# A change to a kernel

A Trainium2 kernel in Tile. Each change is traced through the code before it is run; then its result is given, and at the end why.

## The reference

~~~python
import numpy as np
import jax
import jax.numpy as jnp
def _softmax(x, axis=-1):
    return jax.nn.softmax(x, axis=axis)
def _gelu(x):
    return jax.nn.gelu(x, approximate=True)
def _silu(x):
    return jax.nn.silu(x)
def _sigmoid(x):
    return jax.nn.sigmoid(x)
def _layernorm(x, axis=-1, eps=1e-5):
    m = jnp.mean(x, axis=axis, keepdims=True)
    v = jnp.var(x, axis=axis, keepdims=True)
    return (x - m) / jnp.sqrt(v + eps)
def _scatter_add(tgt, idx, src, axis=0):
    return tgt.at[idx].add(src)
def _segment_sum(src, seg, n):
    return jax.ops.segment_sum(src, seg, n)
kernel_name = 'mk_adj_resnorm_d2_adj_512_050c91'
def setup_inputs(seed: int = 0):
    np.random.seed(seed)
    _w = jnp.asarray
    def _rec_inputs():
        import jax
        import jax.numpy as jnp
        _gk = jax.random.key(seed)
        x = -0.0002928 + 1 * jax.random.normal(jax.random.fold_in(_gk, 1), (3327, 512), jnp.float32)
        _a = jax.random.bernoulli(jax.random.fold_in(_gk, 2), 0.00961827, (3327, 3327))
        _af = _a.astype(jnp.float32)
        adj = _af
        return x, adj
    x, adj = _rec_inputs()
    def _L0_gnn_setup():
        import jax, jax.numpy as jnp
        import numpy as np
        N = 8192
        D = 512
        L = 2
        NEG_SLOPE = 0.01
        def _gat_layer(x, W, adj):
            proj = x @ W
            Wh, Ws = jnp.split(proj, 2, axis=-1)
            scores = Wh @ Ws.T
            a = jax.nn.softmax(scores, axis=-1) * adj
            out = a @ Wh
            out = out + x
            return jax.nn.leaky_relu(out, NEG_SLOPE)
        key = jax.random.key(seed)
        k1, k2, k3 = jax.random.split(key, 3)
        inputs = jax.random.normal(k1, (N, D), dtype=jnp.float32)
        adj = jax.random.randint(k2, (N, N), 0, 2).astype(jnp.float32)
        W_stack = jax.random.normal(k3, (L, D, 2 * D), dtype=jnp.float32) * (1.0 / np.sqrt(D))
        return {'inputs': inputs, 'adj': adj, 'W_stack': W_stack}
    _L0_gnn_all = _L0_gnn_setup()
    _L0_gnn_in = {k: v for k, v in _L0_gnn_all.items() if k in ('W_stack', )}
    del _L0_gnn_all
    def _L1_gnn_setup():
        import jax, jax.numpy as jnp
        import numpy as np
        def _bin_sign(v):
            return jnp.sign(v)
        def _bin_sign_z(v):
            return jnp.maximum(jnp.sign(v), 0.0)
        key = jax.random.key(seed)
        k1, k2, k3 = jax.random.split(key, 3)
        N, D_IN, D_OUT = (8192, 512, 512)
        x = jax.random.normal(k1, (N, D_IN), dtype=jnp.float32)
        support = jax.random.uniform(k2, (N, N), dtype=jnp.float32)
        weight = jax.random.normal(k3, (D_OUT, D_IN), dtype=jnp.float32)
        return {'x': x, 'support': support, 'weight': weight}
    _L1_gnn_all = _L1_gnn_setup()
    _L1_gnn_in = {k: v for k, v in _L1_gnn_all.items() if k in ('weight', )}
    del _L1_gnn_all
    return {
        "x": x,
        "adj": adj,
        "L0_gnn_W_stack": _L0_gnn_in["W_stack"],
        "L1_gnn_weight": _L1_gnn_in["weight"],
    }
def reference(x, adj, L0_gnn_W_stack, L1_gnn_weight):
    import jax
    import jax.numpy as jnp
    def _L0_gnn_ref(inputs, adj, W_stack):
        import jax, jax.numpy as jnp
        import numpy as np
        N = 8192
        D = 512
        L = 2
        NEG_SLOPE = 0.01
        def _gat_layer(x, W, adj):
            proj = x @ W
            Wh, Ws = jnp.split(proj, 2, axis=-1)
            scores = Wh @ Ws.T
            a = jax.nn.softmax(scores, axis=-1) * adj
            out = a @ Wh
            out = out + x
            return jax.nn.leaky_relu(out, NEG_SLOPE)
        x = inputs
        for l in range(W_stack.shape[0]):
            x = _gat_layer(x, W_stack[l], adj)
        return x
    def _L1_gnn_ref(x, support, weight):
        import jax, jax.numpy as jnp
        import numpy as np
        def _bin_sign(v):
            return jnp.sign(v)
        def _bin_sign_z(v):
            return jnp.maximum(jnp.sign(v), 0.0)
        bw = _bin_sign(weight)
        ba = _bin_sign_z(x)
        xw = ba @ bw.T
        out = support @ xw
        return jax.nn.relu(out)
    x = _layernorm(x + _L0_gnn_ref(x, adj, L0_gnn_W_stack), axis=-1)
    x = _layernorm(x + _L1_gnn_ref(x, adj, L1_gnn_weight), axis=-1)
    return x
_drawn_inputs = setup_inputs
def setup_inputs(seed=0):
    import zlib
    import numpy as np
    out = dict(_drawn_inputs(seed))
    spreads = {}
    factors = {}
    for name, (base, spread) in spreads.items():
        noise = np.random.default_rng([zlib.crc32(name.encode()), seed]).standard_normal(out[name].shape)
        drawn = base * np.exp(spread * noise) if base else spread * noise
        out[name] = jnp.asarray(drawn.astype(out[name].dtype))
    for name, factor in factors.items():
        out[name] = (out[name] * factor).astype(out[name].dtype)
    return out
~~~

## The kernel

This version passes the check below. Parts that the changes do not touch are left out, as marked.

~~~python
from contextlib import ExitStack
import concourse.bass as bass
import concourse.tile as tile
from concourse import mybir
from concourse.bass import ts
from concourse.masks import make_identity
from concourse._compat import with_exitstack
F32 = mybir.dt.float32
F16 = mybir.dt.float16
F8 = mybir.dt.float8e4
BF16 = mybir.dt.bfloat16
I32 = mybir.dt.int32
# ... lines 13 to 16 left out
P = 128
# ... lines 18 to 20 left out
HW = CW // 2
# ... lines 22 to 47 left out
):
    nc = tc.nc
    N, D = x.shape
    L = w_stack.shape[0]
# ... lines 52 to 69 left out
    keep = ctx.enter_context(tc.tile_pool(name="keep", bufs=1))
    ring = ctx.enter_context(tc.tile_pool(name="ring", bufs=2))
    ops = ctx.enter_context(tc.tile_pool(name="ops", bufs=2))
    small = ctx.enter_context(tc.tile_pool(name="small", bufs=4))
    ps_ch = ctx.enter_context(tc.tile_pool(name="ps_ch", bufs=3, space=PSUM))
    ps_acc = ctx.enter_context(tc.tile_pool(name="ps_acc", bufs=4, space=PSUM))
    ps_tr = ctx.enter_context(tc.tile_pool(name="ps_tr", bufs=1, space=PSUM))
    LOOK = 2 * NQ + 5
    SBUFS = LOOK + 4
    def slot(shape, dtype, name):
        return ring.tile(shape, dtype, tag="s", bufs=SBUFS, name=name)
# ... lines 81 to 101 left out
    deg = keep.tile([P, NQ, HW], F8, name="deg")
    nc.vector.memset(deg.rearrange("p g i -> p (g i)").bitcast(F32), 0.0)
    dull = keep.tile([P, 2 * HW], F8, name="dull")
# ... lines 105 to 112 left out
    adj_d = tc.dram_tile([NQ, P, NQ, 2, HW], F8, name="adj_d")
# ... lines 114 to 182 left out
    def left_sums(a11, a12, a21, a22, s1, s2, s3, s4, eng=nc.vector):
        return sums_by(
            eng, (s1, a21, a22, ALU.add), (s2, s1, a11, ALU.subtract),
            (s3, a11, a21, ALU.subtract), (s4, a12, s2, ALU.subtract),
# ... lines 187 to 194 left out
        for w, _ in todo:
# ... lines 196 to 205 left out
        at = [
            ((i + 0.5) / len(part), n, do) if callable(do) else (do[0], n, do[1])
            for n, part in enumerate(lists) for i, do in enumerate(part)
        ]
        for _, _, do in sorted(at, key=lambda e: e[:2]):
# ... lines 211 to 235 left out
        at = {n: held[n // 4][:, n % 4] for n in range(6)}
# ... lines 237 to 317 left out
    def sums_w(l):
        wsum_of[l] = ops.tile([P, 4, 2, HD], F32, tag="gb", bufs=1, name=f"wsum_{l}")
# ... lines 320 to 340 left out
    def project(l, pre):
# ... lines 342 to 356 left out
        def transpose_first(lane, pair):
            pool, tag = lane
            if pair == 0:
                xTs[0] = pre.tile([P, KD, CW], F32, tag="xT", bufs=2, name=f"xT_{l}_0")
# ... lines 361 to 369 left out
        def transpose_x_begin(c):
            xTs[c] = pre.tile([P, KD, CW], F32, tag="xT", bufs=2, name=f"xT_{l}_{c}")
# ... lines 372 to 379 left out
        wa = pre.tile([P, KD, D], F32, tag="wa", bufs=1, name=f"wa_{l}")
# ... lines 381 to 395 left out
        m = pre.tile([P, KD, D], F32, tag="m", bufs=1, name=f"m_{l}")
        if l == 0:
            m_of[l] = [m[:, 0:2], m[:, 2:4]]
        msum = pre.tile([P, 4, 2, HD], F32, tag="msum", bufs=1, name=f"msum_{l}")
# ... lines 400 to 565 left out
    def attention(l, att):
# ... lines 567 to 574 left out
        ga = ops.tile([P, 7, 2, HW], F32, tag="ga", bufs=1, name=f"ga_{l}")
        gb = ops.tile([P, 5, 2, HW], F32, tag="gb", bufs=1, name=f"gb_{l}")
# ... lines 577 to 629 left out
        def quad_scores(c, i):
            mine = halves_of(c)
            w = len(mine) * P
            for q in (2 * i, 2 * i + 1):
                for g in mine:
                    sc[g, q] = slot([P, 2, HW], F32, f"s_{l}_{g}_{q}")
            lo, hi = mine[0], mine[-1]
# ... lines 637 to 642 left out
            def fresh(n):
                at[n] = att.tile([P, w], F32, tag=n, bufs=1, name=f"q{n}_{l}_{c}_{i}")
# ... lines 645 to 673 left out
            for r, b, name in (
                (11, "P", "c10"), (8, "Q", "c21"), (23, "P", "c11"), (14, "Q", "c31"),
                (22, "Q", "u2"), (1, "P", "c30"), (25, "Q", "u3"), (20, "R", "c01"),
                (4, "P", "c20"), (13, "R", "c00"),
            ):
                got.append((place[r] + 0.03, lambda b=b, name=name: keep_as(b, name)))
            for r, b, name, other in (
                (16, "R", "c10", "c10"), (12, "P", "c31", "c31"), (9, "R", "c11", "c11"),
                (21, "Q", "c10", "c10"), (7, "P", "c00", "c00"), (24, "S", "u3", "u3"),
                (6, "P", "c01", "c01"), (5, "Q", "c01", "c01"), (15, "S", "c20", "c20"),
                (18, "P", "c21", "c21"), (2, "Q", "c11", "c11"), (10, "T", "c21", "c21"),
                (17, "V", "c30", "c30"), (0, "T", "c31", "c31"),
            ):
                got.append((
                    place[r] + 0.082, lambda name=name, b=b, other=other: out(name, b, other)
                ))
            got += [
                (place[21] + 0.09, lambda: seed("Q", "u2")),
                (place[6] + 0.09, lambda: more("c30")),
                (4.2, lambda: more("c00")),
            ]
            tops = [(g, q) for q in (2 * i, 2 * i + 1) for g in mine]
            for n, (g, q) in enumerate(tops):
                place_ = ((4.79, 5.49, 5.79, 6.49) if i < NQ // 2 - 1 else (4.35, 4.79, 5.35, 5.79))[n]
                got.append((place_, lambda g=g, q=q: maximum(g, q)))
            for at_, do in got:
                k = int(at_ // 1)
                early.setdefault(v + k, []).append((at_ - k, do))
        def maximum(i, q):
            t = sc[i, q]
            if q == NQ - 1 and pad:
                nc.vector.tensor_scalar(
                    t[:, 1], t[:, 1], there[:, 0:1], there[:, 1:2], ALU.mult, ALU.add
                )
            if q == 1:
                top[i] = att.tile([P, 2, HW], F32, tag=f"top{i % 2}", bufs=1,
                                  name=f"top_{l}_{i}")
                nc.vector.tensor_tensor(top[i], sc[i, 0], t, ALU.max)
            elif q > 1:
                nc.vector.tensor_tensor(top[i], top[i], t, ALU.max)
        def scores(c, q, s):
            if dense(c) and q // 2 in quads:
                if (q % 2, s) == (0, 0):
                    quad_scores(c, q // 2)
                return []
            mine = halves_of(c)
            if s == 0:
                for i in mine:
                    sc[i, q] = slot([P, 2, HW], F32, f"s_{l}_{i}_{q}")
            w = len(mine) * P
            lo, hi = sc[mine[0], q][:, :, :w], sc[mine[-1], q][:, :, HW - w :]
            c11, c21, c12, c22 = lo[:, 0], lo[:, 1], hi[:, 0], hi[:, 1]
            def copied(name, bank):
                ch[name] = att.tile([P, w], F32, tag=name, bufs=1, name=f"{name}_{l}_{c}_{q}")
                nc.scalar.copy(ch[name], ch[bank])
            def z1():
                product(c, q, "Z", A11, B11, True)
                ch["X"] = ps_ch.tile([P, w], F32, tag="ch", name=f"pX_{l}_{c}_{q}")
                nc.scalar.copy(ch["X"], ch["Z"])
            def y5():
                product(c, q, "Y", S1, T1, True)
                copied("p5", "Y")
            def z6():
                product(c, q, "Z", S2, T2, False)
                copied("u2", "Z")
            def y3():
                product(c, q, "Y", S4, B22, False)
            def add12():
                nc.vector.tensor_tensor(c12, ch["Y"], ch["u2"], ALU.add)
            def z7():
                product(c, q, "Z", S3, T3, False)
            def add22():
                nc.vector.tensor_tensor(c22, ch["Z"], ch["p5"], ALU.add)
            def x2():
                product(c, q, "X", A12, B21, False)
                nc.scalar.copy(c11, ch["X"])
            def z4():
                product(c, q, "Z", A22, T4, False)
                nc.scalar.copy(c21, ch["Z"])
            if s == 1:
# ... lines 754 to 760 stand in the diff
                    for i, plan in zip(mine, plans):
                        for (n, at), do in zip(plan, column_max(i)):
                            early.setdefault(v + n, []).append((at, do))
            if s == 0:
                return [(0.06, z1), (0.31, y5), (0.56, z6), (0.81, y3), (0.94, add12)]
            return [
                (0.02, z7), (0.15, add22), (0.35, x2), (0.68, z4),
            ] + [(0.62, lambda i=i: maximum(i, q)) for i in mine[1:]]
        def column_max(g):
            w = HW // B
            part = small.tile([P, w], F32, tag="mxq", bufs=1, name=f"mxq_{l}_{g}")
            quad = small.tile([P, P // B, w], F32, tag="mx4", bufs=1, name=f"mx4_{l}_{g}")
            whole = small.tile([P, w], F32, tag="mx", bufs=1, name=f"mx_{l}_{g}")
            t = top[g]
            folded, turned = t[:, 0], t[:, 1]
            copy = nc.vector.tensor_copy if g < 1 else nc.scalar.copy
            def offsets():
                off[g] = att.tile([P, HW], F32, tag="off", bufs=1, name=f"off_{l}_{g}")
                return off[g]
            def fold():
                nonlocal folded
                if g % 2:
                    folded = att.tile([P, HW], F32, tag="fold", bufs=1, name=f"fold_{l}_{g}")
                nc.vector.tensor_tensor(folded, t[:, 0], t[:, 1], ALU.max)
            def turn():
                nonlocal turned
                if g % 2:
                    turned = offsets()
                nc.vector.transpose(turned, folded)
                nc.vector.reduce_max(
                    part, turned.rearrange("p (r u) -> p r u", u=B), axis=AX.X
                )
            def across():
                for a in range(P // B):
                    copy(quad[:B, a], part[ts(a, B)])
                nc.vector.reduce_max(
                    whole[:B], quad[:B].rearrange("p a r -> p r a"), axis=AX.X
                )
            def along():
                for a in range(1, P // B):
                    copy(whole[ts(a, B)], whole[:B])
            def back():
                to = off[g] if g % 2 else offsets()
                nc.vector.transpose(
                    to.rearrange("p (r u) -> p r u", u=B),
                    whole.unsqueeze(2).to_broadcast([P, w, B]),
                )
                if half_cols(g)[1] < HW:
                    nc.vector.memset(to[:, half_cols(g)[1] :], -FAR)
            return fold, turn, across, along, back
        def load_adj(g, q):
            i0, n = half_cols(g)
            at = att.tile([P, 2, HW], F32, tag="adj", bufs=4, name=f"adj_{l}_{g}_{q}")
            adj[g, q] = at
            def some(j, m, w=HW):
                k = j * N + i0
                if k + m * N <= N * N:
                    return adjT.rearrange("j i -> (j i)")[k : k + m * N].rearrange(
                        "(j i) -> j i", i=N
                    )[:, :w]
                return adjT[j : j + m, i0 : i0 + w]
            j1, j2 = 2 * q * P, (2 * q + 1) * P
            r = rows(2 * q + 1)
            if r == P:
                nc.sync.dma_start(
                    out=at, in_=some(j1, 2 * P).rearrange("(a p) i -> p a i", p=P)
                )
                return
            nc.sync.dma_start(out=at[:, 0], in_=some(j1, P))
            cut = r - r % 16
            nc.sync.dma_start(out=at[:cut, 1], in_=some(j2, cut))
            nc.sync.dma_start(out=at[cut : r - 1, 1], in_=some(j2 + cut, r - 1 - cut))
            nc.sync.dma_start(out=at[r - 1 : r, 1, :n], in_=some(j2 + r - 1, 1, n))
            if n < HW:
                nc.sync.dma_start(out=at[r - 1 : r, 1, n:], in_=some(j2 + r - 2, 1)[:, n:])
            nc.sync.dma_start(out=at[r:, 1], in_=some(j2, P - r))
        def spread(g):
            nc.scalar.copy(beside[l][:, 0], off[g])
        def shift(g, q):
            s = sc[g, q]
            at = beside[l][:, 0:1]
            nc.vector.tensor_tensor(s, s, at.to_broadcast([P, 2, HW]), ALU.subtract)
        def exponential(g, q):
            if q == 0:
                total[g] = att.tile([P, 2, HW], F32, tag="total", name=f"total_{l}_{g}")
                nc.scalar.activation(total[g], sc[g, q], AF.Exp)
            nc.scalar.activation(sc[g, q], sc[g, q], AF.Exp)
        def running(g, q):
            if q > 0:
                nc.vector.tensor_tensor(total[g], total[g], sc[g, q], ALU.add)
        def masked(g, q):
            s = sc[g, q]
            nc.vector.tensor_tensor(s, s, adj[g, q], ALU.mult)
# ... lines 854 to 860 stand in the diff
            for a in range(2):
                nc.gpsimd.tensor_tensor(deg[:, g], deg[:, g], adj[g, q][:, a], ALU.add, saturate=False)
        def keep_blocks(g, q):
            nc.gpsimd.dma_start(out=adj_d[g][:, q], in_=adj.pop((g, q, "b")))
        def exact(g, q):
            at = adj.pop((g, q))
            i = g * NQ + q
            at = at.rearrange("p a i -> p (a i)")
            nc.vector.scalar_tensor_tensor(
                dull, at, 0.0, at, ALU.is_gt, ALU.not_equal, accum_out=cnt[:, i : i + 1],
                saturate=False,
            )
        def sums(g, q, s):
            t = att.tile([P, 3, P], F32, tag="as", bufs=3, name=f"as_{l}_{g}_{q}")
            a11, a21, a12, a22 = s[:, 0, :P], s[:, 0, P:], s[:, 1, :P], s[:, 1, P:]
            s2, s3, s4 = (t[:, i] for i in range(3))
            nc.gpsimd.tensor_tensor(s3, a11, a21, ALU.subtract)
            nc.gpsimd.tensor_tensor(a21, a21, a22, ALU.add)
            nc.gpsimd.tensor_tensor(s2, a21, a11, ALU.subtract)
            nc.gpsimd.tensor_tensor(s4, a12, s2, ALU.subtract)
            asum[g, q] = a11, a12, s2, s3, a21, s4, a22
        def load_ws(g, q):
            t = att.tile([P, 4, HD], F32, tag="ws", bufs=WS, name=f"ws_{l}_{g}_{q}")
            nc.sync.dma_start(out=t, in_=ws_d[l][q])
            ws[g, q] = t
        def values(g, q):
            sc.pop((g, q))
            a = asum.pop((g, q))
            t = ws.pop((g, q))
            w = wh[q]
            b = w[:, 0], w[:, 1], t[:, 1], t[:, 2], t[:, 0], w[:, 2], t[:, 3]
            if q == 0:
                acc[g] = [
                    ps_acc.tile([P, 2, HD], F32, tag="acc", name=f"acc_{l}_{g}_{i}")
                    for i in range(4)
                ]
            def one(i):
                nc.tensor.matmul(
                    acc[g][i // 2][:, i % 2], a[i], b[i],
                    start=(q == 0 and i % 2 == 0), stop=(q == NQ - 1), skip_group_check=True,
                )
            got = [((i + 0.5) / 7, lambda i=i: one(i)) for i in range(7)]
            if q == NQ - 1:
                got += [
                    (at, lambda i=i: take_out(g, i))
                    for i, at in ((1, 0.34), (3, 0.59), (5, 0.91), (6, 1.06))
                ]
            return got
        def take_out(g, i):
            def s(name):
                out_[name] = att.tile([P, HD], F32, tag=f"o{name}", bufs=1,
                                      name=f"o{name}_{l}_{g}")
                return out_[name]
            if i == 1:
                out_[g] = [
                    ring.tile([P, D], F32, tag="h", name=f"h_{l}_{t}") for t in half_tiles(g)
                ]
            lo, hi = (out_.get(g) or (None, None))
            if i == 1:
                nc.scalar.copy(s("p1"), acc[g][0][:, 0])
                nc.vector.tensor_tensor(lo[:, :HD], acc[g][0][:, 1], out_["p1"], ALU.add)
            elif i == 3:
                nc.vector.tensor_tensor(s("u2"), acc[g][1][:, 0], out_["p1"], ALU.add)
                nc.vector.tensor_tensor(s("u3"), acc[g][1][:, 1], out_["u2"], ALU.add)
            elif i == 5:
                c12 = lo[:, HD:]
                nc.vector.tensor_tensor(c12, acc[g][2][:, 0], out_["u2"], ALU.add)
                nc.vector.tensor_tensor(hi[:, HD:], acc[g][2][:, 0], out_["u3"], ALU.add)
                nc.vector.tensor_tensor(c12, acc[g][2][:, 1], c12, ALU.add)
            elif i == 6:
                nc.vector.tensor_tensor(hi[:, :HD], acc[g][3][:, 0], out_["u3"], ALU.add)
        def finish(g):
            sm = total[g][:, 0]
            nc.gpsimd.tensor_tensor(sm, sm, total[g][:, 1], ALU.add)
            pz = beside[l][:, 1].rearrange("p (i r) -> p i r", i=2)
            rz = small.tile([P, 2], F32, tag="rz", name=f"rz_{l}_{g}")
            hs = out_.pop(g)
            mine = half_tiles(g)
            held = {}
            def norm():
# ... lines 941 to 944 left out
            def fetch(i):
                t = mine[i]
# ... lines 947 to 951 left out
            def scaled(i):
                r = rows(mine[i])
# ... lines 954 to 957 left out
            def leaky(i):
                hh = hs[i]
                r = rows(mine[i])
# ... lines 961 to 963 left out
            def stored(i):
                t, hh = mine[i], hs[i]
# ... lines 966 to 975 left out
            def statistics(i):
                t, hh = mine[i], hs[i]
# ... lines 978 to 981 left out
            def signs(i):
                t, hh = mine[i], hs[i]
                r = rows(t)
                top_ = att.tile([P, HD], F16, tag="op1", bufs=1, name=f"ba_{t}")
# ... lines 986 to 988 left out
                if g < SOON:
                    to = att.tile([P, HD], F16, tag="ou2", bufs=1, name=f"pk_{t}")
# ... lines 991 to 1041 left out
                early.setdefault(n1 - 4 + n, []).append((0.95, lambda n=n: load_h(n)))
        else:
            end = len(ahead) - LOOK
            parts = []
            for i in range(2 * KD):
                h, t = divmod(i, KD)
                early[end - 22 + 2 * i] = [(0.9, lambda h=h, t=t: load_w_laid(l + 1, h, t))]
                early.setdefault(end - 6 + i, []).append(
                    (0.75, lambda h=h, t=t: turn_w(l + 1, h, t))
                )
            def begin_m():
                m_of[l + 1] = [
                    ops.tile([P, 2, D], F32, tag="xs", name=f"m{e}_{l + 1}") for e in range(2)
                ]
            early[end + 3] = [(0.9, lambda: load_w(l + 1, 0))]
            n = len(steps) - end - 3
            early[end + 2] = [(0.2, begin_m)]
            for i, do in enumerate(product_m(l + 1, ch_lane)):
                early.setdefault(end + 3 + i * n // (KD * KD), []).append(
                    (0.3 + 0.4 * (i % 2), do)
                )
            early.setdefault(end + 7, []).append((0.6, lambda: parts.extend(sums_w(l + 1))))
            def turn_first(a):
                if a == 0:
                    x_first[l + 1] = ops.tile(
                        [P, KD, CW], F32, tag="ga", bufs=1, name=f"xT_{l + 1}_0"
                    )
                turn_x(x_first[l + 1], a, laid.pop(0))
            def load_first(a):
                laid.append(slot([P, P // B, P], F32, f"xr_{l + 1}_{a}"))
                load_laid(nc.sync, laid[-1], x1_d[ts(a, P), :], P)
            def keys_of_first(a):
                of, todo = key_sums(l + 1, a, a, x_first[l + 1])
                run(todo)
                keys_first[l + 1, a] = of, []
            laid, n = [], len(steps)
            for a in range(CT):
                early.setdefault(n - 9 + a, []).append((0.9, lambda a=a: load_first(a)))
                early.setdefault(n - 4 + a // 2, []).append((0.45, lambda a=a: turn_first(a)))
            for a in range(CT // 2):
                early.setdefault(n - 2, []).append((0.6 + a / 10, lambda a=a: keys_of_first(a)))
            for i in range(4):
                early.setdefault(end + 7 + i, []).append((0.65, lambda: parts.pop(0)()))
        first = NQ * (NQ - 3) - 4
        mine = [i for i, e in enumerate(steps) if e[1] % L == l]
        late = [i for i in mine if i >= first][::-1]
        alone = list(range(11 - LOOK, -2, 2))
        room = [i for i, e in enumerate(steps[:first]) if e[1] % L != l and 3 <= e[1] < 10]
        places = alone + [
            room[n * len(room) // (len(late) - len(alone))] for n in range(len(late) - len(alone))
        ]
        blocks = {i: steps[i] for i in mine if i < first}
        blocks.update({i: steps[j] for i, j in zip(places, late)})
        later, after = [], []
        for v in range(-LOOK - 4, len(steps)):
            u = v + LOOK
            if 0 <= v + WS - 1 < len(steps):
                load_ws(*steps[v + WS - 1])
            if 0 <= v + 4 < len(steps):
                load_adj(*steps[v + 4])
            if v + 4 in blocks and (v + 4 < 0 or blocks[v + 4] != steps[v + 4]):
                load_adj(*blocks[v + 4])
            if 0 <= u + 2 < len(ahead):
                c, q, h = ahead[u + 2]
                if h == 0:
                    load_xs(c, q)
            if u == -4:
                load_gs(0, 0, 7)
            c, i = divmod(u, 2 * NQ)
            if 0 <= c < NC - 1 and 22 <= i < 25:
                load_gs(c + 1, 2 * i - 44, 1 if i == 24 else 2)
            if dense(c) and i == 0 and quads:
                for n, at, do in query_sums(c):
                    early.setdefault(v + n, []).append((at, do))
            work, after = after, []
            if 0 <= c < NC - 1 and i == 2 * NQ - 1:
                work += [
                    (at, lambda c=c, n=n: load_gs(c + 1, n)) for n, at in ((5, 0.43), (6, 0.8))
                ]
            if 0 <= v + 3 < len(steps):
# ... lines 1122 to 1134 stand in the diff
                    (0.6, lambda: narrow(*of)), (0.61, lambda: degrees(*of)),
                    (0.66, lambda: exact(*of)),
                ]
                after.append((0.5, lambda of=of: keep_blocks(*of)))
            if later and (last or v + 2 not in blocks or len(later) > 5 - v % NQ // 2):
                work += [(0.8, later.pop(0))]
            if 0 <= u < len(ahead):
                work += scores(*ahead[u])
            if v >= 0:
                work += values(*steps[v])
            work += early.get(v, [])
            for _, do in sorted(work, key=lambda e: e[0]):
                do()
            if v >= 0 and steps[v][1] == NQ - 1:
                later += finish(steps[v][0])
            if last:
                load_products(v)
        if not last:
            for do in later:
                do()
            return
        some = part(1, 0, EARLY) + part(2, 0, EARLY)
        for n, do in enumerate(later):
            do()
            for e in some[20 * n : 20 * n + 20]:
                aggregate(*e)
        finale(att)
    JL = 4
    NS = -(-NQ // JL)
    SOON = NQ - 3
    EARLY = NQ - 1
    pk, ah, po, whole = {}, {}, {}, {}
    def packed(t):
        return pk[t // 4][:, t % 4]
    def load_products(v):
        n = v - NQ * SOON - NQ
        if n == -1:
            for j in (5, 6):
                pk[j] = slot([P, 4, HD], F16, f"pk_{j}")
            if rows(NT - 1) < P:
                nc.gpsimd.memset(packed(NT - 1), 0.0)
        if 0 <= n < SOON:
            if n % 2 == 0:
                pk[n // 2] = pk.get(n // 2) or slot([P, 4, HD], F16, f"pk_{n // 2}")
            a = n % 2 * 2
            nc.sync.dma_start(
                out=pk[n // 2][:, a : a + 2], in_=pk_d[:, 2 * n : 2 * n + 2]
            )
        n = v - NQ * (NQ - 2) - 5
        if 0 <= n < NS:
            load_aggregate(0, n)
        n = v - NQ * NQ + 3 * NS
        if 0 <= n < 3 * NS:
            load_aggregate(1 + n // NS, n % NS)
    def part(g, lo, hi):
        if g == NQ - 1:
            return [(g, p, a, e) for e in range(2) for p in range(lo, hi) for a in range(2)]
        return [(g, p, a, e) for p in range(lo, hi) for a in range(2) for e in range(2)]
    def load_aggregate(g, s):
        n = min(JL, NQ - s * JL)
        t = slot([P, JL, 2, HW], F8, f"ahl_{g}_{s}")
        nc.sync.dma_start(out=t[:, :n], in_=adj_d[g][:, s * JL : s * JL + n])
        for p in range(n):
            ah[g, s * JL + p] = t[:, p]
    def aggregate(g, p, a, e):
        if (p, a, e) == (0, 0, 0):
            pool, tag = tr_lane if g % 4 == 3 else ch_lane
            if g == NQ - 1:
                po[g] = [pool.tile([P, HW], F32, tag=tag, name=f"agg_{g}_{k}") for k in range(2)]
            else:
                whole[g] = pool.tile([P, 2, HW], F32, tag=tag, name=f"agg_{g}")
                po[g] = [whole[g][:, 0], whole[g][:, 1]]
        begin = (p, a) == (0, 0) and (e == 0 or g == NQ - 1)
        nc.tensor.matmul(
            po[g][e], packed(2 * p + a)[:, ts(e, P)], ah[g, p][:, a],
            start=begin, stop=(p, a) == (NQ - 1, 1), skip_group_check=True,
        )
    r_of, h_of, pw, out_of, late = {}, {}, {}, {}, {}
    def constants(lo, hi):
        if lo == 0:
            late["nmr"] = small.tile([P, NT], F32, tag="nmr", bufs=1, name="nmr")
            late["near"] = small.tile([P, 1], F32, tag="near", bufs=1, name="near")
# ... lines 1217 to 1232 left out
    def checks_of():
        def exact_all():
            late["bad"] = small.tile([P, 2], F32, tag="bad", bufs=1, name="bad")
# ... lines 1236 to 1249 left out
        def across():
            flag = small.tile([1, 1], F32, tag="flag", bufs=1, name="flag")
            late["flag"] = small.tile([1, 1], I32, tag="flag_i", bufs=1, name="flag_i")
# ... lines 1253 to 1258 left out
    def finale(att):
# ... lines 1260 to 1328 left out
        work = [(3.6, lambda: cut(2)), (3.72, lambda: part_two(2))]
        for g in range(3, NQ):
            todo = part(g, 0, NQ)
            work += [
# ... lines 1333 to 1335 left out
            if g + 1 < NQ:
                work += [
                    (g + s / NS, lambda g=g, s=s: load_aggregate(g + 1, s)) for s in range(NS)
                ]
            if g < g0:
                work += [(g + 1.0, lambda g=g: cut(g)), (g + 1.06, lambda g=g: part_two(g))]
        for t in range(NT):
            at = first + gap * t
            at = {NT - 6: NQ - 1.46, NT - 4: NQ - 0.52, NT - 3: NQ - 0.38}.get(t, at)
            if t % 2 == 0 and t >= 6:
                work.append((at - 2.0, lambda t=t: load_h(t // 2)))
            if t >= 4:
                work.append((min(at - 1.0, g0), lambda t=t: standard(t)))
            if t < NT - 2:
                work += [
# ... lines 1351 to 1355 left out
        work += [
# ... lines 1357 to 1360 left out
        work.append((g0 - 1.4, lambda: flagged.append(
            nc.values_load(late["flag"][0:1, 0:1], min_val=0, max_val=2 * CW)
        )))
        for _, do in sorted(work, key=lambda e: e[0]):
# ... lines 1365 to 1377 left out
        with cmp.Else():
            for t in range(NT):
# ... lines 1380 to 1408 left out
                h = h_of[t] = att.tile([P, D], F32, tag="adj", bufs=4, name=f"hf_{t}")
# ... lines 1410 to 1414 left out
    for l in range(L):
        with tc.tile_pool(name=f"pre{l}", bufs=1, reuse_waits="tile") as pre:
            with tc.manual_schedule():
                project(l, pre)
        with tc.tile_pool(name=f"att{l}", bufs=2, reuse_waits="tile") as att:
# ... lines 1420 to 1447 left out
~~~

## The check

Each version is built for the chip and then run in the instruction-level simulator with its race detector on. The run must end, and the outputs must be finite and agree with the reference within bounds. A version can fail by a data race, a semaphore race, a deadlock, NaN or inf, wrong values, a read of memory that it has not written, or a refusal by the build. The simulator fills memory that was never written with NaN and refuses most reads of bytes that still belong to an earlier tile. Tile gives a tile its slot at its first write; tiles of one tag take their slots in the order in which the code first writes them, while other ready work may be reordered; a deadlock over slots is found when the kernel is built.

## Change 1, to the kernel above

~~~diff
--- before.py
+++ after.py
@@ -754,7 +754,7 @@
                 after.append((-0.05, lambda: maximum(mine[0], q)))
                 if q == NQ - 1:
                     plans = [
-                        ((1, -0.04), (1, 0.2), (1, 0.6), (2, 0.16), (2, 0.17)) if mine[0] == 0
+                        ((1, -0.04), (1, 0.2), (1, 0.97), (2, 0.16), (2, 0.17)) if mine[0] == 0
                         else ((1, -0.04), (1, 0.2), (1, 0.7), (2, 0.02), (2, 0.3)),
                         ((2, 0.68), (5, 0.83), (6, 0.83), (7, 0.83), (8, 0.83)),
                     ]
@@ -854,7 +854,7 @@
             sums(g, q, s)
         def narrow(g, q):
             t = adj[g, q, "b"] = att.tile(
-                [P, 2, HW], F8, tag="adj_b", bufs=2, name=f"ab_{l}_{g}_{q}"
+                [P, 2, HW], F8, tag="adj_b", bufs=3, name=f"ab_{l}_{g}_{q}"
             )
             nc.scalar.copy(t, adj[g, q], saturate=False)
         def degrees(g, q):
@@ -1122,13 +1122,12 @@
                 s3 = steps[v + 3]
                 if not any(s3):
                     work.append((-0.02, lambda: spread(0)))
-                at = 0.12 if v >= 0 else 0.33 if v < -2 else 0.45
-                work += [(0.0, lambda: shift(*s3)), (at, lambda: exponential(*s3))]
+                work += [(0.25, lambda: shift(*s3)), (0.75, lambda: exponential(*s3))]
                 if s3[1] == NQ - 1 and s3[0] + 1 < NQ:
                     work.append((0.9, lambda: spread(s3[0] + 1)))
             if 0 <= v + 2 < len(steps):
                 s2 = steps[v + 2]
-                work += [(0.2, lambda: running(*s2)), (0.48, lambda: masked(*s2))]
+                work += [(0.56, lambda: running(*s2)), (0.48, lambda: masked(*s2))]
             if v + 2 in blocks:
                 of = blocks[v + 2]
                 work += [
~~~

### Trace

1. The hunks, in order.
 - Plan for `mine[0] == 0`: the third entry moves from (1, 0.6) to (1, 0.97). It places `across` of column 0, with tags "mx4" and "mx".
 - `narrow`: tag "adj_b" goes from 2 to 3 buffers of [P, 2, 256] F8.
 - `shift` moves from 0.0 to 0.25, and `exponential` from 0.12/0.33/0.45 to 0.75. Both act on `sc[s3]`; `shift` also reads `beside`, and `exponential` also writes "total" at q == 0.
 - `running` moves from 0.2 to 0.56. `masked` stays at 0.48. Both act on `sc[s2]`, and `running` also on `total`.

2. Constants. N = 3327 gives 26 row tiles, so NQ = 13. HW = 256, since the half sums slice columns at P and 2P. LOOK = 2·13 + 5 = 31 and SBUFS = 35. Within one v the order is `sorted(work, key=lambda e: e[0])`, and each `do()` issues its instructions in that order.

3. Does `across` still precede `along`? For c = 0, q = 12, s = 1, u = 25 and v = -6. `fold` falls at v = -5 (-0.04), `turn` at -5 (0.2) and `across` at -5 (0.97). `along` is at -4 (0.16) and `back` at -4 (0.17). `spread(0)` runs when v + 3 = 0, at v = -3 (-0.02), after `back`. Column 1 folds at -4 (0.68) and turns at v = -1, so it writes the single "mxq" slot only after column 0 has read it. The order holds.

4. Does the third "adj_b" buffer harm anything? It adds 2·256·1 = 512 bytes per partition. `keep_blocks` still pops the tile that `narrow` wrote, and the third slot cannot add a wait of one "adj_b" tile for another. The full pool total cannot be formed from the printed lines, and the growth is small.

5. Does `shift` at 0.25 still read the right offsets? `spread(s3[0] + 1)` is at 0.9, after `shift` at 0.25 and `exponential` at 0.75 of the last q. The next step's `shift` finds the new column of `beside`. For g = 1, `back` is at v = -6 + 8 = 2 and `spread(1)` at v = 9. This closes.

6. Does `exponential` at 0.75 still precede its readers? Block (g, q) has index k in `steps`. `exponential` runs at v = k - 3 (0.75), and `masked` and `running` at v = k - 2. The earliest of these is 0.48 of the following step, so the order is kept. For k = 0 that is v = -3, then -2. For k = 168, the last, it is 165, then 166.

7. What is the order of `running` and `masked` inside step k - 2? Before the change `running` (0.2) came before `masked` (0.48). Now `masked` is at 0.48 and `running` at 0.56, so the sort calls `masked` first. `masked` does `nc.vector.tensor_tensor(s, s, adj[g, q], ALU.mult)` in place on `sc[g, q]`. `running` then does `nc.vector.tensor_tensor(total[g], total[g], sc[g, q], ALU.add)` on the same tile.

8. Could `running` still see unmasked data? No second copy exists: `exponential` writes `sc[g, q]` in place, and only q == 0 gets its own copy in `total[g]`. The dependency follows code order, so the add reads the product with adj. The tail `sums(g, q, s)` that closes this part also runs `nc.gpsimd.tensor_tensor(a21, a21, a22, ALU.add)` on s. Some lines before it are left out; if it belongs to `masked`, the add reads a quarter that is already summed.

9. By trips: k = 0 has q = 0 and `running` does nothing, so `total` holds true exponentials. At k = 1, v = -1, `total` gains masked values. The same holds for k = 84 (g = 6, q = 6) and for k = 168. Twelve of the thirteen key blocks lose about 99 % of their entries, as adj has density 0.0096.

10. How large is the effect? The denominator is the softmax sum over all keys, and the mask applies only afterwards. Scores have a spread near 22, so one key dominates a row. It usually lies outside block 0 and is usually masked out. That row's Z is then far too small. In about 32 of 288 rows a key with adj = 1 dominates the remainder, and its weight rises from near 0 to near 1. That adds a full Wh row of unit size, which `_layernorm` does not remove.

11. Could this be NaN instead? Z keeps all 256 keys of block 0. Their maximum is typically some 20 below the row's maximum, which is well inside fp32 exp range. Z stays positive.

12. Race or deadlock? Every moved access goes through tiles that Tile tracks. The slot order of "s" is unchanged, and "total" is first written later than before, with two buffers. Neither is suggested.

13. Weighing: steps 7 to 10 give a certain numerical fault on every schedule. Space for 512 bytes is the only open point and is unlikely to refuse the build. The forecast is finite but wrong outputs.

Verdict before the run: it gives wrong values (chance of passing: 2 in 100).

### Result

The version produced NaN or inf.

~~~text
NonfiniteError: rz_1_0_12586 has 126 nonfinite elements, 98.4375%
~~~

## Trying a fix

Steps 7 to 9 found this fault; step 11 missed its consequence. With `masked` before `running`, layer 0's Z becomes tiny, so `rz` magnifies the rounding left by the seven-product cancellation. Layer 1's scores then likely spread until Z underflows: 126 of 128 reciprocals in `rz_1_0` nonfinite. `running` must precede `masked`.

~~~diff
--- before.py
+++ after.py
@@ -1128,5 +1128,5 @@
             if 0 <= v + 2 < len(steps):
                 s2 = steps[v + 2]
-                work += [(0.56, lambda: running(*s2)), (0.48, lambda: masked(*s2))]
+                work += [(0.47, lambda: running(*s2)), (0.48, lambda: masked(*s2))]
             if v + 2 in blocks:
                 of = blocks[v + 2]
~~~

At 0.47 `running` adds the untouched exponentials before `masked` multiplies and `sums` overwrites a quarter of the same tile. `exponential` at 0.75 of the preceding step still comes first, and `running` stays later than its old 0.2. No tile, count or slot order is added by the patch. The remaining risk is a second fault hidden by this one: the third "adj_b" buffer has already been built, and the other moved entries keep their order on the printed lines. Chance of passing: 92 in 100.

The patched version passed the check.

The run confirms that this order ends the nonfinite values; the patched version was not run on a chip. It does not show the assumed path through layer 0's rounding, which stays an inference. The patch cures the fault and adds no ordering beyond what the sum needs. It gives up `running` after `masked`, though 0.47 is still later than 0.2. Moving `masked` to between 0.56 and 0.6 is another place to mend, untested.

## Why change 1 failed

The rule comes from the reference and the code: the reference applies the mask after the softmax, so this denominator must be summed before the mask overwrites its terms in place. Before the change, 0.2 against 0.48 in the sorted list was all that protected it, because dependencies follow the order of the calls. `sums` mixes two queries' halves before the division by Z, so a tiny Z is not harmless. A chip would be harmed too: the instructions order the wrong arithmetic there as well.

The trace in hindsight. Steps 7 to 9 found the real inversion, but step 11 dismissed NaN or inf. It took "Their maximum is typically some 20 below the row's maximum" for both layers and never carried layer 0's wrong output into layer 1.

Step 10 treated the weight as rising only to near 1. That holds for exact arithmetic, not for the printed Strassen form. `s2`, `s3` and `s4` combine `[:P]` and `[P:]`, which are different queries, and `take_out` cancels them before any division by Z. `sums` and `take_out` showed the mixing before the run. The lines of `finish` that form and apply `rz` are left out, so that the division comes after `take_out` is read from where `finish` is called.

Step 8 left open whether `sums(g, q, s)` belongs to `masked`. The hunk's context line follows the printed multiply directly, so it does, and `a22` is also counted twice in the late sum. Step 13 then ranked wrong values first without following both layers.

To carry over. When a changed order alters a softmax denominator, follow the smallest possible denominator through any Strassen-style mixing of rows and into the next layer before choosing between finite errors and inf.
